# Sharing the last edge group's row scaling between VectorE and ScalarE, and moving block 26's self-loop product to another bank and a later point

A Trainium2 kernel in raw Bass, reviewed for correctness before it was run.

## The reference

~~~python
import numpy as np
import jax
import jax.numpy as jnp
def _softmax(x, axis=-1):
    return jax.nn.softmax(x, axis=axis)
def _gelu(x):
    return jax.nn.gelu(x, approximate=True)
def _silu(x):
    return jax.nn.silu(x)
def _sigmoid(x):
    return jax.nn.sigmoid(x)
def _layernorm(x, axis=-1, eps=1e-05):
    m = jnp.mean(x, axis=axis, keepdims=True)
    v = jnp.var(x, axis=axis, keepdims=True)
    return (x - m) / jnp.sqrt(v + eps)
def _scatter_add(tgt, idx, src, axis=0):
    return tgt.at[idx].add(src)
def _segment_sum(src, seg, n):
    return jax.ops.segment_sum(src, seg, n)
kernel_name = 'mk_gnn_preln_d2_gnn_r8_1e8d78'
def setup_inputs(seed: int=0):
    np.random.seed(seed)
    _w = jnp.asarray
    def _rec_inputs():
        import jax
        import jax.numpy as jnp
        _gk = jax.random.key(seed)
        x = -0.0001126 + 1 * jax.random.normal(jax.random.fold_in(_gk, 1), (3750, 256), jnp.float32)
        src = jax.random.randint(jax.random.fold_in(_gk, 2), (120000,), 0, 3750, jnp.int32)
        dst = jnp.minimum((3750 * jax.random.uniform(jax.random.fold_in(_gk, 3), (120000,)) ** 2.0).astype(jnp.int32), 29999)
        _o = jnp.argsort(dst, stable=True)
        src = src[_o]
        dst = dst[_o]
        edge_type_8 = jax.random.randint(jax.random.fold_in(_gk, 12), (120000,), 0, 8, jnp.int32)
        return (x, src, dst, edge_type_8)
    x, src, dst, edge_type_8 = _rec_inputs()
    def _L0_gnn_setup():
        import jax, jax.numpy as jnp
        import numpy as np
        N_NODES = 3750
        N_EDGES = 60000
        IN_FEAT = 256
        OUT_FEAT = 256
        N_RELS = 8
        N_HEADS = 4
        HEAD_DIM = OUT_FEAT // N_HEADS
        LEAKY_SLOPE = 0.2
        key = jax.random.key(seed)
        ks = jax.random.split(key, 8)
        inputs = jax.random.normal(ks[0], (N_NODES, IN_FEAT), dtype=jnp.float32)
        conv_weights = jax.random.normal(ks[1], (N_RELS, N_HEADS, IN_FEAT, HEAD_DIM), dtype=jnp.float32) * (1.0 / np.sqrt(IN_FEAT))
        attn_l = jax.random.normal(ks[2], (N_RELS, N_HEADS, HEAD_DIM), dtype=jnp.float32) * 0.1
        attn_r = jax.random.normal(ks[3], (N_RELS, N_HEADS, HEAD_DIM), dtype=jnp.float32) * 0.1
        h_bias = jax.random.normal(ks[4], (OUT_FEAT,), dtype=jnp.float32) * 0.02
        edge_src = jax.random.randint(ks[5], (N_EDGES,), 0, N_NODES, dtype=jnp.int32)
        edge_dst = jax.random.randint(ks[6], (N_EDGES,), 0, N_NODES, dtype=jnp.int32)
        edge_type = jax.random.randint(ks[7], (N_EDGES,), 0, N_RELS, dtype=jnp.int32)
        return {'inputs': inputs, 'conv_weights': conv_weights, 'attn_l': attn_l, 'attn_r': attn_r, 'h_bias': h_bias, 'edge_src': edge_src, 'edge_dst': edge_dst, 'edge_type': edge_type}
    _L0_gnn_all = _L0_gnn_setup()
    _L0_gnn_in = {k: v for k, v in _L0_gnn_all.items() if k in ('conv_weights', 'attn_l', 'attn_r', 'h_bias')}
    del _L0_gnn_all
    def _L1_gnn_setup():
        import jax, jax.numpy as jnp
        import numpy as np
        N_NODES = 2500
        N_EDGES = 80000
        D = 256
        N_RELS = 8
        N_BASES = 4
        LN_EPS = 1e-05
        key = jax.random.key(seed)
        ks = jax.random.split(key, 8)
        node_feats = jax.random.normal(ks[0], (N_NODES, D), dtype=jnp.float32)
        src = jax.random.randint(ks[1], (N_EDGES,), 0, N_NODES, dtype=jnp.int32)
        dst = jax.random.randint(ks[2], (N_EDGES,), 0, N_NODES, dtype=jnp.int32)
        edge_types = jax.random.randint(ks[3], (N_EDGES,), 0, N_RELS, dtype=jnp.int32)
        basis = jax.random.normal(ks[4], (N_BASES, D, D), dtype=jnp.float32) * (1.0 / np.sqrt(D))
        comp = jax.random.normal(ks[5], (N_RELS, N_BASES), dtype=jnp.float32) * (1.0 / np.sqrt(N_BASES))
        loop_w = jax.random.normal(ks[6], (D, D), dtype=jnp.float32) * (1.0 / np.sqrt(D))
        h_bias = jnp.zeros((D,), dtype=jnp.float32)
        ln_gamma = jnp.ones((D,), dtype=jnp.float32)
        ln_beta = jnp.zeros((D,), dtype=jnp.float32)
        return {'node_feats': node_feats, 'src': src, 'dst': dst, 'edge_types': edge_types, 'basis': basis, 'comp': comp, 'loop_w': loop_w, 'h_bias': h_bias, 'ln_gamma': ln_gamma, 'ln_beta': ln_beta}
    _L1_gnn_all = _L1_gnn_setup()
    _L1_gnn_in = {k: v for k, v in _L1_gnn_all.items() if k in ('basis', 'comp', 'loop_w', 'h_bias', 'ln_gamma', 'ln_beta')}
    del _L1_gnn_all
    return {'x': x, 'src': src, 'dst': dst, 'edge_type_8': edge_type_8, 'L0_gnn_conv_weights': _L0_gnn_in['conv_weights'], 'L0_gnn_attn_l': _L0_gnn_in['attn_l'], 'L0_gnn_attn_r': _L0_gnn_in['attn_r'], 'L0_gnn_h_bias': _L0_gnn_in['h_bias'], 'L1_gnn_basis': _L1_gnn_in['basis'], 'L1_gnn_comp': _L1_gnn_in['comp'], 'L1_gnn_loop_w': _L1_gnn_in['loop_w'], 'L1_gnn_h_bias': _L1_gnn_in['h_bias'], 'L1_gnn_ln_gamma': _L1_gnn_in['ln_gamma'], 'L1_gnn_ln_beta': _L1_gnn_in['ln_beta']}
def reference(x, src, dst, edge_type_8, L0_gnn_conv_weights, L0_gnn_attn_l, L0_gnn_attn_r, L0_gnn_h_bias, L1_gnn_basis, L1_gnn_comp, L1_gnn_loop_w, L1_gnn_h_bias, L1_gnn_ln_gamma, L1_gnn_ln_beta):
    import jax
    import jax.numpy as jnp
    def _L0_gnn_ref(inputs, conv_weights, attn_l, attn_r, h_bias, edge_src, edge_dst, edge_type):
        import jax, jax.numpy as jnp
        import numpy as np
        N_NODES = 3750
        N_EDGES = 60000
        IN_FEAT = 256
        OUT_FEAT = 256
        N_RELS = 8
        N_HEADS = 4
        HEAD_DIM = OUT_FEAT // N_HEADS
        LEAKY_SLOPE = 0.2
        feat_all = jnp.einsum('ni,rhid->rnhd', inputs, conv_weights)
        feat_src_e = feat_all[edge_type, edge_src]
        feat_dst_e = feat_all[edge_type, edge_dst]
        el = jnp.sum(feat_src_e * attn_l[edge_type], axis=-1)
        er = jnp.sum(feat_dst_e * attn_r[edge_type], axis=-1)
        e = jax.nn.leaky_relu(el + er, negative_slope=LEAKY_SLOPE)
        m = jax.ops.segment_max(e, edge_dst, num_segments=N_NODES)
        ex = jnp.exp(e - m[edge_dst])
        denom = jax.ops.segment_sum(ex, edge_dst, num_segments=N_NODES)
        alpha = ex / denom[edge_dst]
        h = jax.ops.segment_sum(alpha[..., None] * feat_src_e, edge_dst, num_segments=N_NODES)
        h = h.reshape(N_NODES, OUT_FEAT) + h_bias
        return h
    def _L1_gnn_ref(node_feats, src, dst, edge_types, basis, comp, loop_w, h_bias, ln_gamma, ln_beta):
        import jax, jax.numpy as jnp
        import numpy as np
        N_NODES = 2500
        N_EDGES = 80000
        D = 256
        N_RELS = 8
        N_BASES = 4
        LN_EPS = 1e-05
        W = jnp.einsum('rb,bio->rio', comp, basis)
        h_all = jnp.einsum('ni,rio->nro', node_feats, W)
        msgs = h_all[src, edge_types]
        agg = jax.ops.segment_sum(msgs, dst, num_segments=node_feats.shape[0])
        rgcn_out = agg + node_feats @ loop_w + h_bias
        h = jax.nn.gelu(rgcn_out + node_feats, approximate=False)
        mu = jnp.mean(h, axis=-1, keepdims=True)
        var = jnp.mean(jnp.square(h - mu), axis=-1, keepdims=True)
        return (h - mu) * jax.lax.rsqrt(var + LN_EPS) * ln_gamma + ln_beta
    h = jnp.maximum(_layernorm(x, axis=-1), 0.0)
    x = x + _L0_gnn_ref(h, L0_gnn_conv_weights, L0_gnn_attn_l, L0_gnn_attn_r, L0_gnn_h_bias, src, dst, edge_type_8)
    h = jnp.maximum(_layernorm(x, axis=-1), 0.0)
    x = x + _L1_gnn_ref(h, src, dst, edge_type_8, L1_gnn_basis, L1_gnn_comp, L1_gnn_loop_w, L1_gnn_h_bias, L1_gnn_ln_gamma, L1_gnn_ln_beta)
    return x
_drawn_inputs = setup_inputs
def setup_inputs(seed=0):
    import zlib
    import numpy as np
    out = dict(_drawn_inputs(seed))
    spreads = {'L1_gnn_h_bias': (0.0, 0.455), 'L1_gnn_ln_gamma': (1.0, 0.2), 'L1_gnn_ln_beta': (0.0, 0.1)}
    factors = {'L0_gnn_h_bias': 2.68}
    for name, (base, spread) in spreads.items():
        noise = np.random.default_rng([zlib.crc32(name.encode()), seed]).standard_normal(out[name].shape)
        drawn = base * np.exp(spread * noise) if base else spread * noise
        out[name] = jnp.asarray(drawn.astype(out[name].dtype))
    for name, factor in factors.items():
        out[name] = (out[name] * factor).astype(out[name].dtype)
    return out
~~~

## The kernel before

This version passed the check below.

Parts that the change does not touch are left out, as marked.

~~~python
from contextlib import ExitStack
import concourse.bass as bass
import numpy as np
from concourse import mybir
N, E, D, NREL, NH, HD = 3750, 120000, 256, 8, 4, 64
NB = 30
TAIL = N - (NB - 1) * 128
PAIRS = (E + NB * 255) // 256
CH = 2 * PAIRS
G = 32
KT = -(-CH // 128)
PAD = KT * 128 - CH
GROUPS = [(PAD, G - PAD)] + [(k, G) for k in range(G, KT * 128, G)]
LEAD = 256
TWOS = -(-E // 256)
NUNIT = TWOS + NB - 1
RING = 40
PLACES = 12
TOLD = 4
SETS = -(-NUNIT // 8)
GROUPS1 = [(k, min(16, NUNIT - k)) for k in range(0, NUNIT, 16)]
BEGINS = [b * E // (NB - 1) // 256 for b in range(NB - 1)] + [TWOS - 1]
ENDS = [(3 * i, 3 * i + 3, 3 * i + 4, 3 * i + 5, 3 * i + 6) for i in range(8)] + [
    (24, 26, 27, 28, 29), (26, 27, 29, 29, None), (27, NB, 31, None, None)]
ER, EC = 125, 960
PARTS = (slice(0, 112), slice(112, ER))
EP = LEAD + E + 128
ROW0 = D + NH
WIDE = NREL * (ROW0 + NH)
CW = 424
FAR = 1048576.0
NEG = -1e30
CUT = 1e31
BIG = float(2.0**100)
F32, I32, BF16, FR = mybir.dt.float32, mybir.dt.int32, mybir.dt.bfloat16, mybir.dt.float32r
UPPER = -4096
ND = 5
CUTS = 15
SIGNS = 21
TURN = 25
EASED = 15
ALU = mybir.AluOpType
ACT = mybir.ActivationFunctionType
AX = mybir.AxisListType.X
VE, SE, SYE, TE = mybir.EngineType.DVE, mybir.EngineType.Activation, mybir.EngineType.SP, mybir.EngineType.PE
def program(nc, x, src, dst, et, w0, al, ar, hb0, basis, comp, loopw, hb1, gam, bet, out):
    tab0 = nc.dram_tensor("tab0", [NB * 128 * NREL, ROW0], F32).ap()
    tab1 = nc.dram_tensor("tab1", [NB * 128 * NREL, D], F32).ap()
    w1d = nc.dram_tensor("w1d", [128, 2, 2048], F32).ap()
    xn = nc.dram_tensor("xn", [NB, 128, D], F32).ap()
    tab1p = tab1.rearrange("(q r) f -> q (r f)", r=NREL)
    sdst = nc.dram_tensor("sdst", [EP, 1], F32).ap()
    skey = nc.dram_tensor("skey", [EP, 1], F32).ap()
    okey = nc.dram_tensor("okey", [E], F32).ap()
    place = nc.dram_tensor("place", [N, 1], F32).ap()
    dlt = nc.dram_tensor("dlt", [KT * 128, 128], BF16).ap()
    typ = nc.dram_tensor("typ", [KT * 128, 128], BF16).ap()
    qd = nc.dram_tensor("qd", [KT * 128, 127], F32).ap()
    maskd = nc.dram_tensor("maskd", [6, KT, 4, 4, G], F32).ap()
    rtot = nc.dram_tensor("rtot", [ER], F32).ap()
    ctx = ExitStack()
    with ctx:
        def sb(name, shape, dt=F32):
            return ctx.enter_context(nc.sbuf_tensor(name, shape, dt))
        def sem(name):
            return ctx.enter_context(nc.semaphore(name))
        def over(name, shape, dt, at):
            return nc.alloc_sbuf_tensor_at(name, shape, dt, offset=at)[tuple(slice(None) for _ in shape)]
        X = sb("X", [128, NB, D])
        acc_at = nc.sbuf_base
        x_at = acc_at - 4 * NB * D
        ACC = sb("ACC", [128, NB * ROW0])
        z_at = nc.sbuf_base
        Z = sb("Z", [128, 2 * G * ROW0])
        FE = Z.rearrange("p (s k f) -> p s k f", s=2, f=ROW0)
        STF = Z[:, 0:2 * NREL * ROW0].rearrange("p (s n) -> p s n", s=2)
        ST = Z[:, 0:2 * NREL * ROW0].rearrange("p (s r f) -> p s r f", s=2, f=ROW0)
        z0 = 2 * NREL * ROW0
        W0 = Z[:, z0:z0 + 4096].rearrange("p (c n) -> p c n", c=2)
        BAS = Z[:, z0 + 4096:z0 + 6144].rearrange("p (c b o) -> p c b o", c=2, b=4)
        PRD = Z[:, z0 + 6144:z0 + 8192]
        oh_at = nc.sbuf_base
        OHZ = sb("OHZ", [128, 2 * G * 128])
        OH = OHZ.rearrange("p (s k d) -> p s k d", s=2, d=128)
        ERB = ACC[:, 6656:6656 + NB * 32]
        DLB = OHZ[:, G * 128:].bitcast(BF16).rearrange("p (s k e) -> p s k e", s=2, e=128)
        ALR = (OHZ[:, 4800:6848], Z[:, z0 + 4096:z0 + 6144])
        DN, SN, TN, KN, JN = (OHZ[0:ER, EC * i:EC * (i + 1)] for i in range(5))
        TK = OHZ[:, 4800:5824].rearrange("p (t e) -> p t e", e=128)
        TL = OHZ[:, 5824:6848].rearrange("p (t e) -> p t e", e=128)
        H = OHZ[:, 6848:7360].rearrange("p (s f) -> p s f", s=2)
        MR = OHZ[0:48, 7360:7872].rearrange("p (g h k) -> p g h k", g=4, h=4)
# ... lines 93 to 95 left out
        DL = sb("DL", [128, KT * 128], BF16)
        KI = sb("KI", [128, KT * 128], I32)
        td_at = nc.sbuf_base
        TD = sb("TD", [128, KT, 128])
        TY = TD[:, :, :].rearrange("p t e -> p (t e)").bitcast(BF16).rearrange("p (s c) -> p s c", s=2)
        iob = sb("iob", [128, 128])
        IDX = sb("IDX", [128, 130])
# ... lines 103 to 111 left out
        WH = over("wh0", [128, 2, WIDE], FR, acc_at)
        WX = over("wx0", [128, 2, WIDE], FR, z_at + 4 * z0 + 32768)
        HX = over("hx0", [128, 2, 2, 256], FR, acc_at + 8 * WIDE)
        W1 = over("w1", [128, 2, 2048], F32, x_at)
        ST1 = over("st1", [128, 4, 512], F32, x_at + 16384)
        XB = over("xb", [128, 2, D], F32, x_at + 24576)
        HT = over("ht", [128, 2, 128], F32, x_at + 26624)
        LWS = over("lws", [128, 2, D], F32, x_at + 27648)
        HB0 = over("hb0s", [128, D], F32, x_at + 29696)
        HB1 = over("hb1s", [1, D], F32, wex_at)
        HXA = over("hxa", [128, 2, ND, 256], FR, dl_at)
        ELB = sb("ELB", [128, ND, 32])
        MT = ACC[:, 5632:7680]
# ... lines 125 to 156 left out
        ERM = sb("ERM", [128, 1024])
        TLB = ERM[:, 0:512].bitcast(BF16).rearrange("p (t e) -> p t e", e=128)
        TYB = ERM[:, 512:1024].bitcast(BF16).rearrange("p (t e) -> p t e", e=128)
        ERG = sb("ERG", [128, G // 2, 96], BF16)
        TI = OHZ[:, 1920:2944].bitcast(I32).rearrange("p (t e) -> p t e", e=128)
# ... lines 162 to 175 left out
        SEL = OHZ[:, 0:2048].rearrange("p (a t c) -> p a t c", a=2, t=KT)
        TDF = TD[:, :, :].rearrange("p t e -> p (t e)")
# ... lines 178 to 181 left out
        EV = sb("EV", [128, G * 4])
        E2 = sb("E2", [128, G * 4])
        QQ = sb("QQ", [128, 129])
        FBW = sb("FBW", [128, 2, 128])
        FW, BW = FBW[:, 0, :], FBW[:, 1, :]
        MXZ = sb("MXZ", [128, 2, 128])
        MX, ZR = MXZ[:, 0, :], MXZ[:, 1, :]
        EX = sb("EX", [128, 128])
        HTL = HT, FBW, MXZ
        PK = sb("PK", [128, 2])
        RV = sb("RV", [1, 2, 128])
        MK = sb("MK", [1, 6, 128])
        MA = sb("MA", [128, 6, KT])
        MB = sb("MB", [128, 4, KT])
        MC = sb("MC", [128, 2, KT])
        sf = sb("sf", [1, 128])
        tb = sb("tb", [1, 128])
        CF = sb("CF", [1, 2, 128])
        CC = sb("CC", [128, 2])
# ... lines 201 to 212 left out
        PB = [ctx.enter_context(nc.psum_tensor(f"PB{i}", [128, 512], F32)) for i in range(8)]
# ... lines 214 to 310 left out
        s_e2, s_et, s_pk, s_row, s_cf, s_cc = (sem(f"s_{n}") for n in ("e2", "et", "pk", "row", "cf", "cc"))
        s_z, s_fx, s_mx, s_zr, s_xr, s_wt, s_fm1, s_ff, s_ef = (
            sem(f"s_{n}") for n in ("z", "fx", "mx", "zr", "xr", "wt", "fm1", "ff", "ef"))
        s_sr, s_pair, s_add, s_acc, s_o1, s_ge, s_pl = (
# ... lines 315 to 323 left out
        d_key = sem("d_key")
        s_prm, s_xn, s_ht, s_own = (sem(f"s_{n}") for n in ("prm", "xn", "ht", "own"))
        d_xb, d_xn = ([sem(f"d_{n}{i}") for i in range(2)] for n in ("xb", "xn"))
        d_st = [sem(f"d_st{j}") for j in range(4)]
        d_back, d_hb = sem("d_back"), sem("d_hb")
        d_el = sem("d_el")
        d_w1 = sem("d_w1s")
        d_off = sem("d_off")
        d_dlt, d_qd, d_mk = (sem(f"d_{n}") for n in ("dlt", "qd", "mk"))
        d_tab = [sem(f"d_tab{i}") for i in range(2)]
        d_gm, d_gq = sem("d_gm"), sem("d_gq")
        d_dlb = [sem(f"d_dlb{i}") for i in range(2)]
        d_typ = sem("d_typ")
        d_ty = [sem(f"d_ty{i}") for i in range(2)]
        d_fe = [sem(f"d_fe{i}") for i in range(2)]
        d_r = [sem(f"d_r{i}") for i in range(RING // 4)]
        s_sel = sem("s_sel")
        d_wj = sem("d_wj")
        d_out = sem("d_out")
        d_rows = sem("d_rows")
        NG = len(GROUPS)
        full = (NB - 1) * 128
        XS = ((0, 2), (2, 6), (6, 14), (14, 22), (22, NB - 1))
        NORMS = [(0, 2), (2, 3), (3, 6)] + [(a, a + 3) for a in range(6, NB, 3)]
        NPAIR = CH // 2
        FIN = len(NORMS) + 1
        VISITS = KT // 2
        def x_of(k):
            return next((i for i, (a, b) in enumerate(XS) if k < b), len(XS))
        def norm_of(b):
            return next(i for i, (a, c) in enumerate(NORMS) if b < c) + 1
        def hx_of(b, i):
            return HXA[:, i, b, :] if b < ND else HX[:, i, b % 2, :]
# ... lines 357 to 391 left out
        def landed1(p):
            return d_r[p % (RING // 4)], sum(16 * min(8, 2 * TWOS - 8 * i) for i in range(p % (RING // 4), p + 1, RING // 4))
        def rows0(g):
            return FE[:, g % 2, 0:GROUPS[g][1], :]
        def added_by(g):
            return NPAIR + sum(GROUPS1[g])
        def finished_in(g):
            return g - 4
        def product_of(r, j):
            return 5 * NB + (5 * r if r < finished_in(NG - 1) else 4 * r + finished_in(NG - 1)) + j + 1
        def own_product(r):
            return product_of(r, 4) if r < finished_in(NG - 1) else product_of(NB, 0) + r - finished_in(NG - 1)
        def moved(r, j):
            return 3 * NB + 4 * r + j + 1
        LATE = finished_in(NG - 1)
        def flip_bank(r):
            return PB[4 if r >= LATE else 1]
        def quarter_bank(r, j):
            return PB[2 + j % 2 if r >= LATE else (0, 6, 7, 1)[j]]
        def own_bank(r):
            return PB[2 + r - LATE if r >= LATE else 0]
        def flipped(r):
            return HTL[max(r - LATE, 0)]
        def block_rows(e, engine, r, t):
            if r == NB - 1:
                return t[full:full + min(128, t.shape[0] - full)]
            at = nc.values_load_multi_w_load_instructions(
                nbi[0:1, r:r + 1], engines=[engine], min_val=0, max_val=(NB - 2) * 128, skip_runtime_bounds_check_because=
                "the table of ranks holds the numbers of blocks 0 to NB - 2, times 128")[1]
            return t[bass.ds(at[0], 128)]
        class Order:
            def __init__(self, own):
                self.own, self.count, self.past = own, {}, []
            def of(self, s=None):
                s = s or self.own
                self.count[s.num] = n = self.count.get(s.num, 0) + 1
                self.past = [(s, n), *self.past[:1]]
# ... lines 429 to 457 left out
        def _(sp):
# ... lines 459 to 623 left out
            for j in range(4):
                sp.wait_ge(d_st[j], 16 * NB)
            sp.wait_ge(s_own, NB)
            for b in range(0, NB, 5):
                sp.dma_start(X[:, b:b + 5, :], xn[b:b + 5].rearrange("b p f -> p b f")).then_inc(d_back, 16)
# ... lines 629 to 634 left out
        def _(pool):
# ... lines 636 to 700 left out
            def fetch(g):
                k0, n = GROUPS[g]
                for k in range(n):
# ... lines 704 to 710 left out
                    at = bass.IndirectOffsetOnAxis(ap=KI[:, k0 + k:k0 + k + 1], axis=0)
                    pool.indirect_dma_start(rows0(g)[:, k, :], None, tab0, at).then_inc(d_fe[g % 2], 16)
            pool.wait_ge(s_mm, 5 * NB)
            pool.wait_ge(s_ev, 3 * NB)
# ... lines 715 to 739 left out
        def _(dv):
# ... lines 741 to 1168 left out
            def types(g):
# ... lines 1170 to 1172 left out
                for i in range(0, 128 * min(n, 8), 512):
                    dv.wait_ge(s_sc, scored(g, i // 512))
                    dv.scalar_tensor_tensor(ERM[0:rows_, i:i + min(512, 2 * w - i)], TY[0:rows_, g % 2, i:i + min(512, 2 * w - i)], own[0:rows_, 1:2],
                                            PB[2 + i // 512][0:rows_, 0:min(512, 2 * w - i)], ALU.is_equal, ALU.mult).then_inc(*o.of(s_ty))
            def onehot0(g, c):
                k0, n = GROUPS[g]
                w = min(8, n - c)
                if g and g < NG - 1:
                    dv.wait_ge(s_pair, min(pair_no(g - 1, c // 2 + 4), pair_no(g, 0)))
                dv.tensor_tensor(OH[:, slot0(g), c:c + w, :], DL[:, k0 + c:k0 + c + w].unsqueeze(2).to_broadcast([128, w, 128]),
                                 (iob[:, :] if c and g == NG - 1 else lanes).unsqueeze(1).to_broadcast([128, w, 128]), ALU.is_equal).then_inc(*o.of(s_oh))
            def scale_rows(g, c):
                s, n = g % 2, GROUPS[g][1]
                w = min(8, n - c)
                f = rows0(g)[:, c:c + w, 0:D].rearrange("p k (h d) -> p k h d", h=4)
                weights = PB[5][:, 256:256 + 4 * n].rearrange("p (h k) -> p k h", h=4)[:, c:c + w, :]
                dv.wait_ge(*o.last(2))
                dv.tensor_tensor(f, f, weights.unsqueeze(3).to_broadcast([128, w, 4, HD]),
                                 ALU.mult).then_inc(*o.of(s_sr))
            def attend(g):
# ... lines 1193 to 1199 left out
                dv.wait_ge(s_es, g + 1)
                dv.tensor_tensor(EV[:, 0:R].rearrange("p (h k) -> p k h", h=4), rows0(g)[:, :, D:ROW0],
                                 PB[4][:, 128:128 + R].rearrange("p (k h) -> p k h", h=4), ALU.add).then_inc(*o.of())
                dv.wait_ge(*o.last())
# ... lines 1204 to 1224 left out
                L, B = RV[:, 0, 0:R], RV[:, 1, 0:R]
# ... lines 1226 to 1269 left out
                dv.wait_ge(s_wt, g + 1)
                dv.tensor_copy(rows0(g)[:, :, D:ROW0],
                               PB[5][:, 256:256 + R].rearrange("p (h k) -> p k h", h=4)).then_inc(*o.of(s_ef))
            def rescale(g):
                at = places[pair_no(g, 0)]
                a = ACC[:, bass.ds(at, D)].rearrange("p (h d) -> p h d", h=4)
                den = ACC[:, bass.ds(dv.snap(at + D, min_val=D, max_val=(NB - 1) * ROW0 + D), 4)]
                dv.wait_ge(*o.last())
                dv.tensor_tensor(a, a, F4[:, :].unsqueeze(2).to_broadcast([128, 4, HD]), ALU.mult).then_inc(*o.of())
                dv.wait_ge(*o.last(2))
                dv.tensor_tensor(den, den, F4[:, :], ALU.mult).then_inc(*o.of())
            def finish(r):
# ... lines 1282 to 1290 left out
                dv.tensor_tensor(sums.rearrange("p (h d) -> p h d", h=4), a,
                                 rc4[:, s, :].unsqueeze(2).to_broadcast([128, 4, HD]), ALU.mult).then_inc(*o.of())
                if r == 0:
                    dv.wait_ge(d_hb, 16)
# ... lines 1295 to 1318 left out
            for g in range(NG):
# ... lines 1320 to 1331 left out
                for q in range(cut[0], min(cut[1], before)):
                    add(q0 - before + q, ROW0)
                next(steps)
                for q in range(cut[1], min(cut[2], before)):
                    add(q0 - before + q, ROW0)
                next(steps, None)
                scale_rows(g, 0)
                for q in range(cut[2], before):
                    add(q0 - before + q, ROW0)
                if g:
                    rescale(g)
                norm = finish(finished_in(g)) if finished_in(g) >= 0 else iter(())
                if g + 1 < NG:
                    next(norm, None)
                for c in range(8, n, 8):
                    scale_rows(g, c)
                    if c == 8 and g + 1 < NG:
                        next(norm, None)
                    if c == 8 or g == NG - 1:
                        for q in range(3 * (c // 8 - 1), 3 * (c // 8)):
                            add(q0 + q, ROW0)
                    elif c == 16:
                        add(q0 + 3, ROW0)
                if g + 1 < NG:
                    types(g + 1)
                if g + 1 < NG:
                    for c in range(8, n, 8):
                        onehot0(g, c)
                    onehot0(g + 1, 0)
                    load_places(g + 1)
                if g == NG - 2:
# ... lines 1363 to 1367 left out
            for q in range(added_in_turn(NG - 1), GROUPS[NG - 1][1] // 2):
                add(pair_no(NG - 1, q), ROW0)
                if q == added_in_turn(NG - 1):
                    next(norm, None)
            for r in range(LATE + 1, NB):
                for _ in finish(r):
                    pass
# ... lines 1375 to 1409 left out
            def scaled(a, b, no):
# ... lines 1411 to 1413 left out
                for r in range(a, b):
# ... lines 1415 to 1418 left out
                    dv.scalar_tensor_tensor(X[:, r, :], t, rs[:, r:r + 1], X[:, r, :], ALU.mult, ALU.add).then_inc(*o.of(s_pl))
            dv.wait_ge(s_own, NB)
            for g in range(len(GROUPS1)):
                units = units_of(g)
                load_units(units)
                for u in units:
                    add1(u)
                    if u % 8 == 7 and u // 8 + 2 < SETS:
                        onehot(u // 8 + 2)
                if g < NB:
# ... lines 1429 to 1442 left out
        def _(ac):
# ... lines 1444 to 1447 left out
            def relu(b):
# ... lines 1449 to 1451 left out
                ac.activation(H[:, b % 2, :], X[:, b, :], ACT.Relu, bias=nmr[:, b:b + 1],
                              scale=rs[:, b:b + 1]).then_inc(*o.of(s_h))
            def upper(b):
                ac.wait_ge(s_hm, b + 1)
                if reuses_hx(b):
                    ac.wait_ge(s_mm, product_no(b - 2, 4))
                ac.activation(hx_of(b, 0), H0[:, b % 2, :], ACT.Copy).then_inc(*o.of(s_hi))
            def columns(b, j):
                s = b % 2
# ... lines 1461 to 1463 left out
                if b >= ND:
                    ac.activation(STF[:, s, CW * j:CW * j + CW], PB[j][:, 0:CW], ACT.Copy).then_inc(*o.of(s_ev))
                else:
                    ac.activation(ST[:, s, 2 * j:2 * j + 2, 0:D], PB[j][:, :].rearrange("p (r f) -> p r f", r=2),
                                  ACT.Copy).then_inc(*o.of(s_ev))
            root(0, 2, 1)
            for b in range(2):
                relu(b)
            for j in range(4):
                n = slice(512 * j, 512 * j + 512)
                for c in range(2):
                    i = 2 * j + c
                    ac.wait_ge(s_wm, i + 1)
                    ac.activation(features(WH[:, c, :], j), two(MT[:, 512 * (i % 4):512 * (i % 4) + 512]), ACT.Copy).then_inc(*o.of(s_wh))
                if j < 2:
                    upper(j)
            def outer_columns(b, j):
                s = b % 2
                ac.wait_ge(s_mm, product_no(b, j))
                if j == 0:
                    ac.wait_ge(d_tab[s], stores(b))
                    ac.activation(STF[:, s, 0:CW], PB[0][:, 0:CW], ACT.Copy).then_inc(*o.of(s_e0))
                    return
                n = NREL * ROW0 - 4 * CW
                ac.activation(STF[:, s, 4 * CW:NREL * ROW0], PB[4][:, 0:n], ACT.Copy).then_inc(*o.of())
                ac.activation(ERB[:, 32 * b:32 * b + 32], PB[4][:, n:n + 32], ACT.Copy).then_inc(*o.of(s_tl))
            for b in range(NB):
                if b >= EASED:
                    outer_columns(b, 0)
                columns(b, 1)
                if b and b + 1 < NB:
                    upper(b + 1)
                columns(b, 2)
                if b == ND - 1:
                    ac.wait_ge(s_wm, 9)
                    ac.activation(weh[:, :, :].rearrange("p c n -> p (c n)"), MT[:, 0:128], ACT.Copy).then_inc(*o.of(s_wh))
                    up = MT[:, 0:128].rearrange("p (c n) -> p c n", c=2)
                    ac.activation(heads(WH), up[:, :, 0:32].rearrange("p c (r h) -> p c r h", h=4), ACT.Copy).then_inc(*o.of(s_wh))
                    ac.activation(WH[:, :, NREL * ROW0:WIDE], up[:, :, 32:64], ACT.Copy).then_inc(*o.of(s_wh))
                columns(b, 3)
                if b >= EASED:
# ... lines 1505 to 1509 left out
                if b + 2 < NB:
                    relu(b + 2)
                if b >= 3 and b % 3 == 0 and b + 3 < NB:
                    root(b + 3, b + 6, 4 + (b - 3) // 3)
                if ND <= b < ND + 10:
# ... lines 1515 to 1517 left out
                    for k in (1 + 2 * (b - ND), 2 + 2 * (b - ND)):
                        ac.wait_ge(*o.last(2))
                        ac.activation(OHZ[0:ER, 4800 + EC * (1 - k % 2):5760 + EC * (1 - k % 2)], JN, ACT.Sign, bias=inc[0:ER, k:k + 1], scale=-1.0,
                                      accum_out=cnp[0:ER, k:k + 1]).then_inc(*o.of(s_sg if k == SIGNS - 1 else None))
            def turned(g):
                d = DLB[:, g % 2, 0:GROUPS[g][1], :].rearrange("p k e -> p (k e)")
                ac.wait_ge(d_dlb[g % 2], 16 * (g // 2 + 1))
                ac.activation(d, d, ACT.Abs, bias=kid[:, 0:1], scale=-1.0).then_inc(*o.of())
                ac.wait_ge(*o.last())
                ac.activation(d, d, ACT.Relu, bias=ones[:, 0:1], scale=-1.0).then_inc(*o.of())
            def stage(g):
                k0, n = GROUPS[g]
# ... lines 1530 to 1535 left out
                for q in range(n // 2):
                    ac.activation(ERG[:, q, :].rearrange("p (i r) -> p i r", i=3), ER3[:, :, bass.ds(at[q], 32)],
                                  ACT.Copy).then_inc(*o.of(s_eg if q == n // 2 - 1 else None))
            def move_quarter(r, j):
                ac.wait_ge(s_mm, product_of(r, j))
                if r:
                    ac.wait_ge(d_st[j], 16 * r)
                ac.activation(ST1[:, j, :], quarter_bank(r, j)[:, :], ACT.Copy).then_inc(*o.of(s_ev))
            def move_own(r):
                ac.wait_ge(s_mm, own_product(r))
                ac.activation(ACC[:, ROW0 * r:ROW0 * r + D], own_bank(r)[:, 0:D], ACT.Copy).then_inc(*o.of(s_own))
            def normed(r):
                root(r, r + 1, FIN + r)
                ac.wait_ge(s_nm, FIN + r)
                if r:
                    ac.wait_ge(s_tr, NB + r)
                ac.activation(H0[:, 1, :], XB[:, r % 2, :], ACT.Relu, bias=nmr[:, r:r + 1], scale=rs[:, r:r + 1]).then_inc(*o.of(s_h))
            def move_flipped(r):
                ac.wait_ge(s_tr, NB + r + 1)
                ac.activation(flipped(r)[:, :, :].rearrange("p c n -> p (c n)"), flip_bank(r)[:, 0:256], ACT.Copy).then_inc(*o.of(s_ht))
            turned(0)
            ac.wait_ge(s_er, 1)
# ... lines 1558 to 1565 left out
            for g in range(NG):
                k0, n = GROUPS[g]
                R = 4 * n
                if g + 1 < NG:
                    turned(g + 1)
                r = finished_in(g - 1)
                if r >= 0:
                    for j in range(4):
                        move_quarter(r, j)
                    move_own(r)
                if g + 1 < NG:
                    stage(g + 1)
                ac.wait_ge(s_z, g + 1)
                ac.activation(fe, fz, ACT.Exp).then_inc(*o.of(s_fx))
                ac.wait_ge(s_zr, g + 1)
                ac.activation(EX[0:R, :], ZR[0:R, :], ACT.Exp).then_inc(*o.of(s_xr))
                r = finished_in(g)
                if r >= 0:
                    normed(r)
                    move_flipped(r)
            for r in range(LATE, NB):
                move_quarter(r, 0)
                if r + 1 < NB:
                    normed(r + 1)
                move_quarter(r, 1)
                move_quarter(r, 2)
                if r + 1 < NB:
                    move_flipped(r + 1)
                move_quarter(r, 3)
            ac.wait_ge(s_oh, batch_no(NG - 1, G))
            for i in range(2):
                ac.wait_ge(s_pt, VISITS + i + 3)
                ac.activation(DL[:, 512 * i:512 * i + 512], PB[i][:, :], ACT.Copy).then_inc(*o.of(s_kt))
            for r in range(LATE, NB):
                move_own(r)
            ac.activation(dn4[:, 0, 0:1], ones[:, 0:1], ACT.Gelu).then_inc(*o.of())
# ... lines 1602 to 1608 left out
        def _(pe):
# ... lines 1610 to 1616 left out
            def product(upper, lower, to, parts):
                for i, hx in enumerate((upper, lower)):
                    for c in range(2):
                        for u in range(2 - i):
                            last = pe.matmul(to, hx[:, 128 * c:128 * c + 128], parts[u](c),
                                             start=(i == 0 and c == 0 and u == 0), stop=(i == 1 and c == 1))
                last.then_inc(s_mm, 1)
            def columns(b, j):
                if b == 0:
                    pe.wait_ge(s_wh, 2 * j + 2)
                    pe.wait_ge(s_wx, 2 * j + 2)
                if b == ND and j == 0:
                    pe.wait_ge(s_wh, 11)
                    pe.wait_ge(s_wx, 11)
                if j == 0:
                    pe.wait_ge(s_hi, b + 1)
                    pe.wait_ge(s_lo, b + 1)
                if b and j == 0:
                    pe.wait_ge(s_e0, b)
                elif j == 4:
                    pe.wait_ge(s_tl, b)
                elif b:
                    pe.wait_ge(s_ev, 3 * (b - 1) + j)
                if b < ND:
# ... lines 1641 to 1653 left out
            def weigh(g, k, n, width, slot):
# ... lines 1655 to 1658 left out
                for i in range(n):
                    last = pe.matmul(p, OH[:, slot, k + i, :], rows0(g)[:, k + i, :], start=(i == 0), stop=(i == n - 1))
                last.then_inc(s_pair, 1)
                pair += 1
# ... lines 1663 to 1668 left out
            def unit(v, at):
                if v >= PLACES and v % 2 == 0:
                    pe.wait_ge(s_add, NPAIR + v - PLACES + 2)
                rows_ = ROWS1[:, bass.ds(at, 2 * D)]
                for i in range(2):
                    last = pe.matmul(place1(v), OH1[:, v // 8 % 2, 2 * (v % 8) + i, :], rows_[:, D * i:D * i + D],
                                     start=(i == 0), stop=(i == 1))
                if v % TOLD == TOLD - 1 or v == NUNIT - 1:
                    last.then_inc(s_pair, 1)
            pe.wait_ge(s_const, 1)
            flip(0)
            flip(1)
            for b in range(NB):
# ... lines 1682 to 1691 left out
                if b >= ND:
                    columns(b, 4)
                elif b == ND - 1:
                    for k in range(ND):
                        rest(k)
# ... lines 1697 to 1733 left out
                                             start=(i == 0), stop=(i == 2))
                last.then_inc(s_sc, 1)
            def select(g):
                n = GROUPS[g][1]
                parts = -(-n // 8)
                pe.wait_ge(s_ty, all_scored(g))
                if g == 0:
                    pe.wait_ge(s_pick, 1)
                for j in range(min(n, 8)):
                    to = PB[4][:, 128:256].rearrange("p (a k h) -> p a k h", a=4, h=4)[:, 0:parts, j, :]
                    last = pe.matmul(to, ERM[0:32 * parts, 128 * j:128 * j + 128],
                                     pick[0:32 * parts, 0:4 * parts].rearrange("p (a h) -> p a h", h=4), start=True, stop=True)
                last.then_inc(s_es, 1)
            def late(g, a, b):
                r = finished_in(g) if g >= 0 else -1
                if a == 4 and 0 <= r < LATE:
                    pe.wait_ge(s_own, r + 1)
                for q in range(a, min(b, GROUPS[g][1] // 2)) if g >= 0 else ():
                    if q % 4 == 0:
                        pe.wait_ge(s_oh if q else s_sr, batch_no(g, 2 * q) + 1)
                        if q and g == NG - 1:
                            pe.wait_ge(s_sr, batch_no(g, 2 * q) + 1)
                    weigh(g, 2 * q, 2, ROW0, slot0(g))
            def flip_block(r):
                pe.wait_ge(s_h, NB + r + 1)
                if r < LATE:
                    pe.wait_ge(s_add, pair_no(r + 4, 1))
                to = flip_bank(r)
                pe.transpose(to[:, 0:128], H0[:, 1, 0:128], ident[:, :])
                pe.transpose(to[:, 128:256], H0[:, 1, 128:256], ident[:, :]).then_inc(s_tr, 1)
            def block_products(r):
                pe.wait_ge(s_ht, r + 1)
                if r == 0:
                    pe.wait_ge(d_wj, 3 * 16)
                for j in range(4):
                    if r < LATE and j < 3:
                        pe.wait_ge(s_add, pair_no(r + 4, j + 2))
                    if r >= LATE and j > 1:
                        pe.wait_ge(s_ev, moved(r, j - 2))
                    elif r > LATE:
                        pe.wait_ge(s_ev, moved(r - 1, j + 2))
                    if LATE <= r < NB - 1 and j == 3:
                        flip_block(r + 1)
                    for c in range(2):
                        last = pe.matmul(quarter_bank(r, j)[:, :], flipped(r)[:, c, :], W1[:, c, 512 * j:512 * j + 512],
                                         start=(c == 0), stop=(c == 1))
                    last.then_inc(s_mm, 1)
            def own_product_of(r):
                h, to = flipped(r), own_bank(r)
                pe.wait_ge(s_ev, moved(r, 0) if r < LATE else moved(NB - 1, 3))
                pe.matmul(to[:, 0:D], ones[0:1, :], HB1[:, :], start=True, stop=False)
                for c in range(2):
# ... lines 1786 to 1802 left out
            pe.matmul(PB[5][:, 264:264 + KT], after, co, start=True, stop=False)
            pe.matmul(PB[5][:, 264:263 + KT], ZR[:, :], co[:, 1:KT], start=False, stop=False)
            pe.matmul(PB[5][:, 264:264 + KT], ident[0:1, :], none, start=False, stop=True).then_inc(s_nx, 1)
            pe.wait_ge(s_m, 4)
            pe.transpose(PB[5][0:48, 384:512], MA[:, :, :].rearrange("p i t -> p (i t)"), ident[:, :]).then_inc(s_mt, 1)
            for half in range(halves(0)):
                scores(0, half)
            select(0)
            pe.wait_ge(s_acc, 1)
            for g in range(NG):
                k0, n = GROUPS[g]
                R = 4 * n
                cut = (10, *cuts(g), 16) if g == NG - 1 else (4, 6, 8, 12, 16)
                if g == NG - 1:
                    late(g - 1, 4, cut[0])
                pe.wait_ge(s_e2, g + 1)
                pe.transpose(PB[4][0:R, 0:128], E2[:, 0:R], ident[:, :]).then_inc(s_et, 1)
                late(g - 1, cut[0], cut[1])
                pe.wait_ge(s_pk, g + 1)
                pe.transpose(PB[5][0:1, 0:R], PK[0:R, 0:1], ident[0:R, 0:R])
                pe.transpose(PB[5][0:1, 128:128 + R], PK[0:R, 1:2], ident[0:R, 0:R]).then_inc(s_row, 1)
                late(g - 1, cut[1], cut[2])
                pe.wait_ge(s_cf, g + 1)
                pe.matmul(PB[4][0:R, 256:257], CF[:, 0, 0:R], ones[0:1, 0:1], start=True, stop=True)
                pe.matmul(PB[4][0:R, 257:258], CF[:, 1, 0:R], ones[0:1, 0:1], start=True, stop=True).then_inc(s_cc, 1)
                late(g - 1, cut[2], cut[3])
                pe.wait_ge(s_xr, g + 1)
                pe.transpose(PB[5][:, 256:256 + R], EX[0:R, :], ident[0:R, 0:R]).then_inc(s_wt, 1)
                if g:
                    pe.wait_ge(s_fm1, g)
                    pe.matmul(PB[4][:, 400:404], OH[0:1, slot0(g), 0, :], fm, start=True, stop=True).then_inc(s_ff, 1)
                late(g - 1, cut[3], cut[4])
                if g + 1 < NG:
                    scores(g + 1, 0)
                late(g, 0, 3)
                if g + 1 < NG and halves(g + 1) > 1:
                    scores(g + 1, 1)
                late(g, 3, 4)
                r = finished_in(g)
                if 0 <= r < LATE:
                    flip_block(r)
                    block_products(r)
                if g + 1 < NG:
                    select(g + 1)
                if 0 <= r < LATE:
                    own_product_of(r)
            late(NG - 1, 4, 14)
            flip_block(LATE)
            late(NG - 1, 14, 16)
            block_products(LATE)
            block_products(LATE + 1)
            block_products(LATE + 2)
            pe.wait_ge(s_sel, 1)
            pe.wait_ge(s_add, NPAIR)
            for t in range(KT):
                to = PB[6 + t // 4][:, 128 * (t % 4):128 * (t % 4) + 128]
                last = pe.matmul(to, ERM[:, 128 * t:128 * t + 128], SEL[:, 0, t, :], start=True, stop=(t == KT - 1))
                if t + 1 < KT:
                    last = pe.matmul(to, ERM[:, 128 * t + 128:128 * t + 256], SEL[:, 1, t + 1, :], start=False, stop=True)
                if t % 4 == 3:
                    last.then_inc(s_pt, 1)
            turn_back(lambda t: TD[:, t, :], (PB[0], PB[1]))
            for r in range(LATE, NB):
                own_product_of(r)
            pe.wait_ge(s_ki, 2)
            pe.wait_ge(s_kt, VISITS + 2)
            pe.wait_ge(s_own, NB)
            seen = -1
            for g in range(len(GROUPS1)):
# ... lines 1872 to 1880 left out
_INS = ['x', 'src', 'dst', 'edge_type_8', 'L0_gnn_conv_weights', 'L0_gnn_attn_l', 'L0_gnn_attn_r', 'L0_gnn_h_bias',
        'L1_gnn_basis', 'L1_gnn_comp', 'L1_gnn_loop_w', 'L1_gnn_h_bias', 'L1_gnn_ln_gamma', 'L1_gnn_ln_beta']
def kernel(**inputs):
# ... lines 1884 to 1887 left out
    for name in _INS:
# ... lines 1889 to 1893 left out
        args.append(nc.dram_tensor(f"in_{name}", a.shape, mybir.dt.from_np(a.dtype), kind="ExternalInput").ap())
    o = nc.dram_tensor("out_0", (N, D), F32, kind="ExternalOutput").ap()
# ... lines 1896 to 1899 left out
~~~

## The change

The change shortens the critical path around the last attention group. ScalarE now scales the last eight row tiles of group `NG - 1` with `ACT.Copy` and a per-partition scale, so VectorE handles only the first 24 and TensorE waits on the new `s_sa` for the rest. The self-loop product of block `LATE - 1` moves to the score bank `PB[2]`, which is idle by then, and is issued after the first late pairs of group 30. Those pairs therefore no longer wait for `s_own`, and a new wait in `block_products(LATE)` protects `PB[2]` before it is used again.

~~~diff
--- before.py
+++ after.py
@@ -17,8 +17,9 @@
 RING = 40
 PLACES = 12
 TOLD = 4
 SETS = -(-NUNIT // 8)
+BY_ACT = G - 8
 GROUPS1 = [(k, min(16, NUNIT - k)) for k in range(0, NUNIT, 16)]
 BEGINS = [b * E // (NB - 1) // 256 for b in range(NB - 1)] + [TWOS - 1]
 ENDS = [(3 * i, 3 * i + 3, 3 * i + 4, 3 * i + 5, 3 * i + 6) for i in range(8)] + [
     (24, 26, 27, 28, 29), (26, 27, 29, 29, None), (27, NB, 31, None, None)]
@@ -337,8 +338,9 @@
         d_ty = [sem(f"d_ty{i}") for i in range(2)]
         d_fe = [sem(f"d_fe{i}") for i in range(2)]
         d_r = [sem(f"d_r{i}") for i in range(RING // 4)]
         s_sel = sem("s_sel")
+        s_sa = sem("s_sa")
         d_wj = sem("d_wj")
         d_out = sem("d_out")
         d_rows = sem("d_rows")
         NG = len(GROUPS)
@@ -408,9 +410,9 @@
             return PB[4 if r >= LATE else 1]
         def quarter_bank(r, j):
             return PB[2 + j % 2 if r >= LATE else (0, 6, 7, 1)[j]]
         def own_bank(r):
-            return PB[2 + r - LATE if r >= LATE else 0]
+            return PB[2 + r - LATE if r >= LATE else 2 if r == LATE - 1 else 0]
         def flipped(r):
             return HTL[max(r - LATE, 0)]
         def block_rows(e, engine, r, t):
             if r == NB - 1:
@@ -1343,9 +1345,10 @@
                 norm = finish(finished_in(g)) if finished_in(g) >= 0 else iter(())
                 if g + 1 < NG:
                     next(norm, None)
                 for c in range(8, n, 8):
-                    scale_rows(g, c)
+                    if g + 1 < NG or c < BY_ACT:
+                        scale_rows(g, c)
                     if c == 8 and g + 1 < NG:
                         next(norm, None)
                     if c == 8 or g == NG - 1:
                         for q in range(3 * (c // 8 - 1), 3 * (c // 8)):
@@ -1578,8 +1581,16 @@
                 ac.wait_ge(s_z, g + 1)
                 ac.activation(fe, fz, ACT.Exp).then_inc(*o.of(s_fx))
                 ac.wait_ge(s_zr, g + 1)
                 ac.activation(EX[0:R, :], ZR[0:R, :], ACT.Exp).then_inc(*o.of(s_xr))
+                if g == NG - 1:
+                    ac.wait_ge(s_ef, g + 1)
+                    rows_ = rows0(g)
+                    for k in range(BY_ACT, n):
+                        for h in range(4):
+                            f = rows_[:, k, HD * h:HD * h + HD]
+                            ac.activation(f, f, ACT.Copy, scale=rows_[:, k, D + h:D + h + 1]).then_inc(
+                                *o.of(s_sa if (k, h) == (n - 1, 3) else None))
                 r = finished_in(g)
                 if r >= 0:
                     normed(r)
                     move_flipped(r)
@@ -1745,14 +1756,16 @@
                                      pick[0:32 * parts, 0:4 * parts].rearrange("p (a h) -> p a h", h=4), start=True, stop=True)
                 last.then_inc(s_es, 1)
             def late(g, a, b):
                 r = finished_in(g) if g >= 0 else -1
-                if a == 4 and 0 <= r < LATE:
+                if a == 4 and 0 <= r < LATE - 1:
                     pe.wait_ge(s_own, r + 1)
                 for q in range(a, min(b, GROUPS[g][1] // 2)) if g >= 0 else ():
                     if q % 4 == 0:
                         pe.wait_ge(s_oh if q else s_sr, batch_no(g, 2 * q) + 1)
-                        if q and g == NG - 1:
+                        if g == NG - 1 and 2 * q >= BY_ACT:
+                            pe.wait_ge(s_sa, 1)
+                        elif q and g == NG - 1:
                             pe.wait_ge(s_sr, batch_no(g, 2 * q) + 1)
                     weigh(g, 2 * q, 2, ROW0, slot0(g))
             def flip_block(r):
                 pe.wait_ge(s_h, NB + r + 1)
@@ -1762,8 +1775,10 @@
                 pe.transpose(to[:, 0:128], H0[:, 1, 0:128], ident[:, :])
                 pe.transpose(to[:, 128:256], H0[:, 1, 128:256], ident[:, :]).then_inc(s_tr, 1)
             def block_products(r):
                 pe.wait_ge(s_ht, r + 1)
+                if r == LATE:
+                    pe.wait_ge(s_own, LATE)
                 if r == 0:
                     pe.wait_ge(d_wj, 3 * 16)
                 for j in range(4):
                     if r < LATE and j < 3:
@@ -1814,8 +1829,9 @@
                 R = 4 * n
                 cut = (10, *cuts(g), 16) if g == NG - 1 else (4, 6, 8, 12, 16)
                 if g == NG - 1:
                     late(g - 1, 4, cut[0])
+                    own_product_of(LATE - 1)
                 pe.wait_ge(s_e2, g + 1)
                 pe.transpose(PB[4][0:R, 0:128], E2[:, 0:R], ident[:, :]).then_inc(s_et, 1)
                 late(g - 1, cut[0], cut[1])
                 pe.wait_ge(s_pk, g + 1)
@@ -1843,9 +1859,9 @@
                     flip_block(r)
                     block_products(r)
                 if g + 1 < NG:
                     select(g + 1)
-                if 0 <= r < LATE:
+                if 0 <= r < LATE - 1:
                     own_product_of(r)
             late(NG - 1, 4, 14)
             flip_block(LATE)
             late(NG - 1, 14, 16)
~~~

## The check

The check is the build for the chip, then a run in the instruction-level simulator with its race detector on. The run must end, and the outputs must be finite and agree with the reference within bounds. The ways it can end:

A. it passes
B. a data race: two accesses to the same memory (SBUF, PSUM or DRAM) that nothing orders, a PSUM bank conflict among them
C. a semaphore race: a wait that different increments can meet, or an increment or clear that is not ordered with a wait and can change what the wait sees
D. deadlock or hang: instructions wait on each other for ever, whether the build finds the cycle, the simulator stops, or the run times out
E. NaN or inf turns up in an output or on the way
F. wrong values: finite, but they differ from the reference by more than the check allows
G. a read of memory that was never written or still holds another tile's data, or an access out of bounds
H. the build refuses the kernel: no space, an operand or instruction that the hardware rules do not allow, or a check of the builder such as low-precision accumulation
I. the chip stops the program with an error

## The review, before the run

**Numbers.** PAIRS = 498, CH = 996, KT = 8 and PAD = 28. GROUPS is one group of 4 tiles and 31 of 32, so NG = 32. `finished_in(31)` gives LATE = 27, so LATE - 1 = 26 belongs to group 30. BY_ACT = 24.

**ScalarE scaling, safe.**
- ScalarE waits `s_ef >= 32`. VectorE posts that after it has copied the weights into `rows0(g)[:, :, D:ROW0]`, so the scale operand at `D + h` is the same (h, k) weight that `scale_rows` read from `PB[5]`.
- VectorE's `attend` has already read the fetched rows by then, so the gather is ordered transitively.
- ScalarE writes k = 24..31 while VectorE writes k < 24, so the bytes are disjoint.
- Only the last of the 32 activations posts `s_sa`. `stage` relies on the same in-order completion for `s_eg`.
- TensorE reads k >= 24 from q = 12. There `2 * q >= BY_ACT` selects `s_sa`, and q = 13..15 follow in order. q = 4 and q = 8 still take `s_sr`. No visible wait needs the fourth `s_sr` increment of group 31.

**Deadlock, not found.** The scaling precedes `normed(27)`, and `flip_block(27)` comes after `late(NG - 1, 4, 14)`. `move_own(26)` now needs `late(30, 4, 10)`. That call needs VectorE adds made before `attend(31)` requires anything further from ScalarE, the same dependence on adds that existed before.

**`s_mm` count, safe.** `product_of(26, 4)` = 285 and `product_of(27, 0)` = 286. No other product falls between the old and the new position of the own product.

**`PB[2]` for the own product, safe.** Its previous contents are the scores of group 31. VectorE reads them in `types(31)`, and `select(31)` waits `s_ty` before the product is issued. The next writer is `block_products(27)`, behind the new `pe.wait_ge(s_own, LATE)`. `HT` is overwritten only by `move_flipped(27)`, after a later transpose on TensorE.

**The removed wait, least trusted.** `if a == 4 and 0 <= r < LATE - 1: pe.wait_ge(s_own, r + 1)` no longer covers r = 26. That wait protected more than the own bank. ScalarE runs `move_quarter(r, 0..3)` and then `move_own(r)`, so `s_own` also implied that all four quarter banks had been read.

For r = 26 the quarters still use `PB[(0, 6, 7, 1)[j]]`. The waits in `flip_block` and `block_products` show that these are the pair banks:
- `PB[1]` is free after pair 0 (`pair_no(r + 4, 1)`).
- `PB[0]` is free after pair 1, `PB[6]` after pair 2 and `PB[7]` after pair 3.

The rotation is therefore 1, 0, 6, 7. Pair q = 4 of group 30 returns to `PB[1]`, which holds quarter 3, and q = 5, 6, 7 return to quarters 0, 1, 2.

The new TensorE order is `block_products(26)`, `select(31)`, then `late(30, 4, 10)`. The waits on that path after `block_products(26)` are:
- `s_ty`, from VectorE's `types(31)`.
- `s_oh`, from VectorE's one-hots of group 30.
- Presumably an `s_add` wait inside the hidden head of `weigh`.

None of these follows ScalarE's reads of block 26. The `s_ev >= moved(26, 0)` wait sits in `own_product_of`, after these pairs, and covers only quarter 0 (value 195, against 198 for quarter 3).

TensorE may therefore start pair 4 in `PB[1]` while ScalarE is still to copy quarter 3 out of it. The Trainium skill's PSUM page says that accesses by two engines to one bank and quadrant must be guarded by semaphores, and that an overlap is an error and not a stall. The physical gap is also short: eight small `select` matmuls against a 512-column ScalarE copy. The missing order was `s_ev >= moved(26, 3)` before q = 4. An unseen `s_ev` wait in the four omitted lines of `weigh` would close this, but the old `s_own` wait would have made such a line redundant.

**Build and numerics.** An fp32 in-place `Copy` with a `[128, 1]` scale is an ordinary ScalarE form. One more semaphore is a small risk.

Chances: A 18%, B 70%, C 1%, D 3%, E 1%, F 3%, G 1%, H 2%, I 1%.

Forecast: B

## The result

The version failed with a data race.

~~~text
PsumBankConflict: PSUM bank conflict (core 0): PE WRITE(PB0) and the earlier Activation READ(PB0) both use PSUM bank 0, partitions 0-31, and nothing orders them: the earlier instruction is Activation instruction #1073 and engine PE is only synchronized with Activation instructions through #1072. Two engines may not access one 2048-byte PSUM bank within the same 32-partition quadrant at the same time, reads included and whether or not their bytes overlap (here partitions 0-127 on Activation and 0-127 on PE): the bank is one single-ported RAM per partition and the hardware does not arbitrate. On trn2 the NEFF runs to completion and NRT reports TRAINIUM_NC_ERROR_TYPE_PSUM_COLLISION (NRT_EXEC_COMPLETED_WITH_ERR, code 1004), a colliding read can return corrupted data and a colliding Activation or DVE write is mostly dropped; measured for every pairing of a PE write, an Activation read or write and a DVE read or write in one block, clean across quadrants and across banks. Order the two with a semaphore wait, or put them on different banks. (neuron-cc's scheduler fences such pairs, in a pass concourse does not run; Tile serializes the accesses to each PSUM bank.)
Prior Instruction I-26465 : ACT Activation wait:S[d_st0]>=416 out=[dt.float32@st1_55_set:[[2048, 128], [1, 512]]] in=[dt.float32@PB0_set:[[512, 128], [1, 512]], 0, 1, 0] func=ActivationFunctionType.Copy  update:S[s_ev]++1
Current Instruction I-32261 :  PE Matmult wait:S[s_add]>=468 out=[dt.float32@PB0_set:[[512, 128], [1, 260]]] in=[dt.float32@Z_set+2600:[[16640, 128], [1, 260]], dt.float32@OHZ_set+1280:[[8192, 128], [1, 128]]] start_tensor_calc=True stop_tensor_calc=False tile_size=(128, 128) tile_position=(0, 0) 
~~~

## The repair

A later version passed the same check. Against the failing version:

~~~diff
--- before.py
+++ after.py
@@ -1751,19 +1751,21 @@
                 if g == 0:
                     pe.wait_ge(s_pick, 1)
                 for j in range(min(n, 8)):
                     to = PB[4][:, 128:256].rearrange("p (a k h) -> p a k h", a=4, h=4)[:, 0:parts, j, :]
                     last = pe.matmul(to, ERM[0:32 * parts, 128 * j:128 * j + 128],
                                      pick[0:32 * parts, 0:4 * parts].rearrange("p (a h) -> p a h", h=4), start=True, stop=True)
                 last.then_inc(s_es, 1)
             def late(g, a, b):
                 r = finished_in(g) if g >= 0 else -1
-                if a == 4 and 0 <= r < LATE - 1:
+                if a == 4 and r == LATE - 1:
+                    pe.wait_ge(s_ev, moved(r, 3))
+                elif a == 4 and 0 <= r < LATE:
                     pe.wait_ge(s_own, r + 1)
                 for q in range(a, min(b, GROUPS[g][1] // 2)) if g >= 0 else ():
                     if q % 4 == 0:
                         pe.wait_ge(s_oh if q else s_sr, batch_no(g, 2 * q) + 1)
                         if g == NG - 1 and 2 * q >= BY_ACT:
                             pe.wait_ge(s_sa, 1)
                         elif q and g == NG - 1:
                             pe.wait_ge(s_sr, batch_no(g, 2 * q) + 1)
                     weigh(g, 2 * q, 2, ROW0, slot0(g))
~~~

## Why

**The fault.** The change stops one wait from applying to block 26:

`if a == 4 and 0 <= r < LATE - 1:` / `pe.wait_ge(s_own, r + 1)`

With LATE = 27 and `finished_in(30)` = 26, that wait used to hold TensorE before pair 4 of group 30 until `move_own(26)` had finished. It guarded two things. One was block 26's own product in `PB[0]`, which the change moved to `PB[2]`. The other was never named in the line. ScalarE runs `move_quarter(26, 0)` to `move_quarter(26, 3)` and then `move_own(26)`, so `s_own` also proved that the four quarter banks had been read. Those banks are `PB[0]`, `PB[6]`, `PB[7]` and `PB[1]`, and they did not move.

**The message, decoded.** The ScalarE instruction waits `S[d_st0]>=416`. In `move_quarter` that wait is `d_st[j], 16 * r`, and 416 = 16 × 26, so this is `move_quarter(26, 0)` reading `PB[0]`.

The TensorE instruction writes 260 columns, which is ROW0. Its offsets are 2600 / 260 = 10 in `Z` and 1280 / 128 = 10 in `OHZ`, so it reads tile 10, the first of pair q = 5.

Its wait is `S[s_add]>=468`. Group 0 has 2 pairs and groups 1 to 29 have 16 each, so 466 pairs come before group 30. The value 468 means that pairs 0 and 1 of group 30 have been added. Pair 5 therefore reuses the bank of pair 1, which is `PB[0]`.

**Why nothing orders them.** The TensorE order in the failing version is `block_products(26)`, `select(31)`, `late(30, 4, 10)`, then `own_product_of(26)`. `block_products(26)` waits `pe.wait_ge(s_ht, r + 1)`, which follows `move_flipped(26)`.

That copy is ScalarE's last work of trip 30. Trip 31 has no `turned`, so `move_quarter(26, 0)` is next. This fits the message, where TensorE is synchronized through #1072 and the read is #1073.

After that, TensorE waits on `s_ty`, `s_oh` and `s_add`, all posted by VectorE. The first wait on block 26's quarter copies is `s_ev >= moved(26, 0)`, and it stands in `own_product_of`, after the pairs. In the earlier version `own_product_of(26)` came before them, and the `s_own` wait followed it.

**The repair.** These two lines remove the fault:

`if a == 4 and r == LATE - 1:` / `pe.wait_ge(s_ev, moved(r, 3))`

The value is 90 + 104 + 3 + 1 = 198, the increment of the last quarter copy. ScalarE makes the copies in order, so this one wait covers all four banks before pair 4. It is a real order on the events that conflicted, so it cures the fault and does not merely quiet the detector. It still does not wait for `move_own(26)`, so the moved own product keeps its later place.

The `elif ... 0 <= r < LATE` branch reaches the same blocks 0 to 25 as before. The ScalarE scaling with `s_sa`, the move to `PB[2]` and the `s_own` wait in `block_products(LATE)` are unchanged in the version that passed, so they did not cause this failure.

**Not settled.** The output printed holds one report. By the same rotation pairs 4, 6 and 7 lacked an order against quarters 3, 1 and 2, but no run shows a conflict there. Whether any value would have been wrong is also not shown.

## On a chip

Yes, it can do harm. The Trainium skill's PSUM page says that two engines in one bank and quadrant at once are not arbitrated: the run ends with status 1004 and a colliding read mostly gets wrong data, which here would be block 26's table rows on their way to `ST1`. Whether the two accesses would overlap in time on a given run is not shown.

## The review in hindsight

The forecast and the cause were right. The deciding step was to ask what the removed wait protected besides the own bank: "`s_own` also implied that all four quarter banks had been read." The bank rotation was then recovered from the waits in `flip_block` and `block_products`, and each wait left on TensorE's path was checked for a link to ScalarE's copies.

The review put pair 4 in `PB[1]` against quarter 3 in the foreground. The tool reported pair 5 in `PB[0]` against quarter 0, which the review had listed as q = 5 returning to quarter 0. It also noted that the `s_ev` wait covering quarter 0 stands after these pairs. The missing order it named, `s_ev >= moved(26, 3)` before q = 4, is the wait that the repair adds.

## What to carry to other kernels

When a buffer moves and a wait is dropped because of it, list everything the wait implied through the program order of the engine that posts it, not only the buffer it seems to name. A wait on the last of several copies that one compute engine makes in order also covers the banks that the earlier copies read. If the wait for the last copy moves later, check that the earlier copies still have a wait, here one on the copy before it. Check also that a wait which covers the same bank has not ended up after the write it should precede.
